# A change to a kernel

A Trainium2 kernel in raw Bass. Each change is traced through the code before it is run; then its result is given, and at the end why.

## The inputs

The reference program's inputs, by name, type and shape:

~~~text
x: float32 [8, 64, 512]
ctx_2048: float32 [8, 1601, 512]
mask_BxS2_bk0: bool [8, 1601]
L0_attn_w_qkv: float32 [512, 1536]
L0_attn_w_out: float32 [512, 512]
L0_ffn_router_w: float32 [64, 512]
L0_ffn_gate_up_proj: float32 [64, 256, 512]
L0_ffn_down_proj: float32 [64, 512, 128]
L0_ffn_shared_gate_w: float32 [128, 512]
L0_ffn_shared_up_w: float32 [128, 512]
L0_ffn_shared_down_w: float32 [512, 128]
L0_ffn_shared_expert_gate_w: float32 [1, 512]
~~~

## The kernel

This version passes the check below. Parts that the changes do not touch are left out, as marked.

~~~python
from contextlib import ExitStack
import concourse.bass as bass
from concourse import mybir
ALU = mybir.AluOpType
ACT = mybir.ActivationFunctionType
F32 = mybir.dt.float32
F32R = mybir.dt.float32r
BF16 = mybir.dt.bfloat16
U8 = mybir.dt.uint8
I32 = mybir.dt.int32
AX_X = mybir.AxisListType.X
P = 128
S = 64
HB = P // S
# ... lines 15 to 17 left out
def build_program(nc, x, ctx_both, mask, consts, w_qkv, w_out, w_router, w_shared, w_expert, out, tokens, rows):
    T, D = x.shape
    NT = T // P
    KD = D // P
    B = T // S
    NCH = ctx_both.shape[0] // B
    FEW = 4
    NCONST = consts.shape[1]
    HEADS, DH = 16, D // 16
    RG = P // DH
    NG = HEADS // RG
    E = w_expert.shape[0]
    I = P
    SC_CTX = float(D) ** -0.5
# ... lines 32 to 35 left out
    TOP = 8
# ... lines 37 to 43 left out
    WE = KD * 2 * I + D
    assert E % GROUP == 0 and GROUP % RING == 0 and RING % GB == 0 and RING % EB == 0 and TOP * T <= NONE
    with ExitStack() as st:
        def sb(name, shape, dt=F32):
            return st.enter_context(nc.sbuf_tensor(name, shape, dt))
        def sem(name):
            return st.enter_context(nc.semaphore(name))
        bank = st.enter_context(nc.psum_tensor("bank", [P, 8, 512], F32))
        ident = sb("ident", [P, P])
        xt = sb("xt", [P, NT, D])
        xn = sb("xn", [P, NT, D])
# ... lines 55 to 76 left out
        sgate = sb("sgate", [P, NT])
        tri_p = sb("tri_p", [P, P], BF16)
        ones = sb("ones", [P, P], BF16)
        ident_b = sb("ident_b", [P, P], BF16)
        rank_rows = sb("rank_rows", [E + 1, E], BF16)
        chosenT = sb("chosenT", [E + 1, NT, P], BF16)
        const, cast = sem("const"), sem("cast")
# ... lines 84 to 90 stand in the diff
        xT_done, xT_ready = sem("xT_done"), sem("xT_ready")
        LN_STEPS = 2 * NT + 2
        def norm_stats(j):
            nc.vector.bn_stats(stats[:, j], xt[:, j]).then_inc(ln_step, 1)
        def norm_tiles(vec, h):
            base = LN_STEPS * h
            vec.wait_ge(ln_step, base + NT)
# ... lines 98 to 100 left out
            nc.vector.tensor_scalar(var[:], mv[:, :, 1], EPS, None, ALU.add).then_inc(ln_step, 1)
# ... lines 102 to 104 left out
            for j in range(NT):
                nc.vector.tensor_scalar(xn[:, j], xt[:, j], mv[:, j, 0:1], rstd[:, j:j + 1],
                                        ALU.subtract, ALU.mult).then_inc(xn_ready, 1)
# ... lines 108 to 125 left out
        with ExitStack() as ph:
            def sbp(name, shape, dt=F32):
                return ph.enter_context(nc.sbuf_tensor(name, shape, dt))
            semp = sem
            BC = B * NCH
            REST = NCH - FEW
            cset = HB * FEW * 2 * D
            assert (cset + REST * 2 * D) <= LATE * WE
            cbuf = [sbp("cbuf", [P, cset])[:].rearrange("p (h c n) -> p h c n", h=HB, c=FEW),
                    flat[:, 0:cset].rearrange("p (h c n) -> p h c n", h=HB, c=FEW)]
            crest = flat[:, cset:cset + REST * 2 * D].rearrange("p (c n) -> p c n", c=REST)
            prob = sbp("prob", [P, 2, FEW * P])
            probT = sbp("probT", [P, 2, FEW, P])
            prest = sbp("prest", [P, REST * P])
            prestT = sbp("prestT", [P, REST, P])
            kc = sbp("kc", [BC, NCONST])
            k_before, k_same = kc[:, 0:BC], kc[:, BC:2 * BC]
            k_place = kc[:, 2 * BC:3 * BC]
# ... lines 144 to 149 stand in the diff
            mneg = sbp("mneg", [BC, P], BF16)
            kept = sbp("kept", [BC, 1])
            keptp = sbp("keptp", [BC, P])
            before = sbp("before", [BC, 2])
            place = sbp("place", [BC, 4])
            sel = sbp("sel", [BC, BC])
# ... lines 156 to 161 stand in the diff
            nmax = sbp("nmax", [P, NT])
            rsum = sbp("rsum", [P, NT, 2])
            rall = sbp("rall", [P, NT])
            rinv = sbp("rinv", [P, NT])
# ... lines 166 to 178 stand in the diff
            x1_ready = semp("x1_ready")
            r_load = [semp(f"r_load{j}") for j in range(NT)]
            r_scores = [semp(f"r_scores{j}") for j in range(NT)]
            r_max = [semp(f"r_max{j}") for j in range(NT)]
            r_exp = [semp(f"r_exp{j}") for j in range(NT)]
            r_pT = [semp(f"r_pT{j}") for j in range(NT)]
            r_copied = [semp(f"r_copied{j}") for j in range(NT)]
            r_pv = [semp(f"r_pv{j}") for j in range(NT)]
            def further(eng, counts, j):
                return eng.If(counts[j] > FEW)
# ... lines 189 to 201 stand in the diff
                        if turn:
                            sp.wait_ge(r_scores[j] if turn <= HB else r_pv[j], turn if turn <= HB else turn - HB)
                        half = turn % HB
                        for c in range(FEW, NCH):
                            r = sp.value_load(order[0:1, (HB * j + half) * NCH + c:(HB * j + half) * NCH + c + 1],
                                              min_val=0, max_val=BC - 1)
                            sp.dma_start(crest[:, c - FEW], ctx_both[bass.ds(r, 1)].rearrange("a p n -> p (a n)")
                                         ).then_inc(r_load[j], 16)
                    sp.wait_ge(r_pv[j], HB)
            with nc.Block() as block:
                @block.sync
                def _(sp):
                    sp.dma_start(mrow[:], mask).then_inc(ld_mask, 16)
                    sp.dma_start(kc[:], consts).then_inc(ld_mask, 16)
                    for t in range(NT):
# ... lines 217 to 233 stand in the diff
                    sp.dma_start(wqkv_sb[:, KD // 2:KD], w_qkv[:, KD // 2:KD]).then_inc(ld_w, 16)
                    load_further(sp, counts, NT - 1)
                @block.gpsimd
                def _(pool):
                    nc.gpsimd.memset(ident[:], 0.0).then_inc(zeroed, 1)
                    nc.gpsimd.memset(rsum[:], 0.0).then_inc(zeroed, 1)
# ... lines 240 to 262 stand in the diff
                    norm_roots(act, 0)
                    copy_turned(act, 0, 2)
                    counts = load_counts(act)
                    act.wait_ge(zeroed, 2)
                    for j in range(NT):
                        b = j % 2
                        act.wait_ge(nmax_ready, j + 1)
# ... lines 270 to 284 left out
                        if j >= 2:
                            act.wait_ge(pv_done, j - 1)
                        nc.scalar.activation(probT[:, b], bank[:, 5].rearrange("p (c q) -> p c q", c=FEW),
                                             ACT.Copy).then_inc(pT_copied, 1)
                @block.vector
                def _(vec):
                    vec.wait_ge(ld_mask, 32)
# ... lines 292 to 297 stand in the diff
                        ins.then_inc(place_step, 1)
                        vec.wait_ge(place_step, n[0])
                    vec.wait_ge(before_done, 1)
                    chain(nc.vector.tensor_copy(before[:], bank[0:BC, 4, 0:2]))
                    chain(nc.vector.tensor_tensor(place[:, 0:1], before[:, 1:2], k_chunk, ALU.add))
# ... lines 303 to 308 stand in the diff
                    vec.wait_ge(sel_ready, 1)
                    vec.wait_ge(order_done, 1)
# ... lines 311 to 316 stand in the diff
                    for j in range(NT):
                        norm_stats(j)
                    norm_tiles(vec, 0)
                    nc.vector.tensor_scalar(mneg[:], mrow[:], -1.0, DROPPED, ALU.add, ALU.mult
                                            ).then_inc(selw_ready, 1)
                    nc.vector.tensor_copy(selb[:], sel[:]).then_inc(selw_ready, 1)
# ... lines 323 to 329 stand in the diff
                        nc.vector.tensor_reduce(rmax[:, j, 0:1], bank[:, b], AX_X, ALU.max).then_inc(max_ready, 1)
                        vec.wait_ge(max_ready, j + 1)
                        with further(vec, counts, j):
                            vec.wait_ge(r_scores[j], HB)
                            nc.vector.tensor_reduce(rmax[:, j, 1:2], bank[:, 2:5].rearrange("p b n -> p (b n)")[:, 0:REST * P],
                                                    AX_X, ALU.max).then_inc(r_max[j], 1)
# ... lines 336 to 339 left out
                        nc.vector.tensor_scalar(nmax[:, j:j + 1], rmax[:, j, 0:1], -SC_CTX, None,
                                                ALU.mult).then_inc(nmax_ready, 1)
                    def readout(j):
# ... lines 343 to 345 left out
                        nc.vector.tensor_reduce(rall[:, j:j + 1], rsum[:, j], AX_X, ALU.add).then_inc(gain_ready, 1)
# ... lines 347 to 349 left out
                        nc.vector.tensor_tensor(gain[:, j:j + 1], rinv[:, j:j + 1], anyv[:, j:j + 1],
                                                ALU.mult).then_inc(gain_ready, 1)
                        vec.wait_ge(gain_ready, 3 * j + 3)
                        vec.wait_ge(pv_done, j + 1)
                        nc.vector.scalar_tensor_tensor(out=xt[:, j], in0=bank[:, 6 + j % 2], scalar=gain[:, j:j + 1],
                                                       in1=xt[:, j], op0=ALU.mult, op1=ALU.add).then_inc(x1_ready, 1)
# ... lines 356 to 360 left out
                            maxima(j + 1)
                        readout(j)
                @block.tensor
                def _(pe):
                    pe.wait_ge(ld_mask, 32)
                    pe.wait_ge(kept_ready, 1)
# ... lines 367 to 381 stand in the diff
                        return (selw[:, b, c] if c < FEW
                                else selb[:, b * NCH + c:b * NCH + c + 1].broadcast_to([BC, S]))
                    def chunk_scores(out_ap, j, half, c, cols):
                        b = HB * j + half
                        for k in range(KD):
                            nc.tensor.matmul(out_ap, xT[:, k, b * S:(b + 1) * S], cols[:, k * P:(k + 1) * P],
                                             start=(k == 0), stop=False)
                        return nc.tensor.matmul(out_ap, chosen(b, c), mneg[:], start=False, stop=True)
# ... lines 390 to 397 stand in the diff
                                    b = HB * j + half
                                    nc.tensor.matmul(bank[half * S:(half + 1) * S, j % 2, c * P:(c + 1) * P],
                                                     xT[:, k, b * S:(b + 1) * S],
                                                     cbuf[j % 2][:, half, c, k * P:(k + 1) * P],
                                                     start=(k == 0), stop=False)
                            for half in range(HB):
                                ins = nc.tensor.matmul(bank[half * S:(half + 1) * S, j % 2, c * P:(c + 1) * P],
                                                       chosen(HB * j + half, c), mneg[:], start=False, stop=True)
                                if c == FEW - 1:
                                    ins.then_inc(scores_done, 1)
                    def further_scores(j):
                        with further(pe, counts, j):
                            for half in range(HB):
                                pe.wait_ge(r_load[j], 16 * REST * (half + 1))
                                for c in range(REST):
                                    ins = chunk_scores(bank[half * S:(half + 1) * S, 2 + c // 4, (c % 4) * P:(c % 4 + 1) * P],
                                                       j, half, FEW + c, crest[:, c])
                                ins.then_inc(r_scores[j], 1)
                    def sum_chunk(j, half, pt, rws, start, stop):
                        return nc.tensor.matmul(bank[half * S:(half + 1) * S, 6 + j % 2], pt[:, half * S:(half + 1) * S],
                                                rws, start=start, stop=stop)
                    def attend(j):
# ... lines 420 to 431 left out
                                                              prest[:, c * P:(c + 1) * P], ident[:])
                                ins.then_inc(r_pT[j], 1)
                            pe.wait_ge(r_copied[j], -(-REST // 4))
                        if j:
                            pe.wait_ge(pT_copied, j)
                        for c in range(FEW):
# ... lines 438 to 445 stand in the diff
                                pe.wait_ge(r_load[j], 16 * REST * (HB + half + 1))
                                for c in range(REST):
                                    ins = sum_chunk(j, half, prestT[:, c], crest[:, c, D:2 * D], False, False)
                                ins.then_inc(r_pv[j], 1)
                            pe.wait_ge(r_pv[j], HB)
                        for c in range(1, FEW):
                            for half in range(HB):
                                ins = sum_chunk(j, half, probT[:, j % 2, c], cbuf[j % 2][:, half, c, D:2 * D],
                                                False, c == FEW - 1)
# ... lines 455 to 461 left out
        with ExitStack() as ph:
            def sbp(name, shape, dt=F32):
                return ph.enter_context(nc.sbuf_tensor(name, shape, dt))
            semp = sem
            qkT = sbp("qkT", [P, 2 * NG, T])
            v = sbp("v", [P, NT, D])
            vswap = sbp("vswap", [P, NT, D])
            sc = sbp("sc", [P, 2, HEADS, S])
            pT = sbp("pT", [P, 2, HEADS // 2, P])
            o = xn
            wout_sb = sbp("wout_sb", [P, KD, D])
            oT = xT
            hmax = sbp("hmax", [P, NT, HEADS])
            hsum = sbp("hsum", [P, NT, HEADS])
            hinv = sbp("hinv", [P, NT, HEADS])
            ci = sbp("ci", [P, SL], I32)
            cp = sbp("cp", [P, 1], I32)
# ... lines 479 to 481 left out
            hs_done, hs_read = semp("hs_done"), semp("hs_read")
# ... lines 483 to 488 left out
            with nc.Block() as block:
                @block.sync
                def _(sp):
# ... lines 492 to 500 left out
                    for half in range(HB):
                        sp.wait_ge(v_ready, NT)
                        lo, hi = half * S, (1 - half) * S
                        sp.dma_start(vswap[lo:lo + S], v[hi:hi + S]).then_inc(vswap_ready, 16)
                    sp.wait_ge(qk_done, 2 * NG)
# ... lines 506 to 512 left out
                def _(pool):
                    nc.gpsimd.iota(ci[:], pattern=[[1, SL]], base=1, channel_multiplier=0).then_inc(const, 1)
                    nc.gpsimd.iota(cp[:], pattern=[[0, 1]], base=0, channel_multiplier=1).then_inc(const, 1)
# ... lines 516 to 523 left out
                    for t, rows_, cols in ((tri_p, P, P), (rank_rows, E, E)):
                        nc.gpsimd.affine_select(out=t[0:rows_], in_=t[0:rows_], compare_op=ALU.is_gt, fill=0.0, base=0,
                                                pattern=[[1, cols]], channel_multiplier=-1).then_inc(const, 1)
                    nc.gpsimd.affine_select(out=ident_b[:], in_=ident_b[:], compare_op=ALU.not_equal, fill=1.0,
                                            base=0, pattern=[[-1, P]], channel_multiplier=1).then_inc(const, 1)
                @block.vector
                def _(vec):
# ... lines 531 to 533 left out
                    nc.vector.tensor_scalar(below1[:], ci[:, 0:OVER], float(SL), None, ALU.mult).then_inc(cast, 1)
                    nc.vector.tensor_copy(info[:, :, :, 0], cp[:].unsqueeze(1).broadcast_to([P, NT, E])).then_inc(cast, 1)
                    for t in range(NT):
                        vec.wait_ge(v_done, t + 1)
                        nc.vector.tensor_copy(v[:, t], bank[:, 4 + t]).then_inc(v_ready, 1)
                    def softmax(j):
                        buf = sc[:, j % 2]
                        vec.wait_ge(hs_done, j + 1)
                        if j >= 2:
                            vec.wait_ge(hpT_done, 2 * (j - 1))
# ... lines 544 to 550 stand in the diff
                        nc.vector.tensor_tensor(buf, buf, hmax[:, j].unsqueeze(2).broadcast_to([P, HEADS, S]),
                                                ALU.subtract).then_inc(sub_ready, 1)
                    def finish(j):
                        vec.wait_ge(hexp_ready, j + 1)
                        nc.vector.tensor_reduce(hsum[:, j], sc[:, j % 2], AX_X, ALU.add).then_inc(hsum_ready, 1)
                        vec.wait_ge(hsum_ready, j + 1)
                        nc.vector.reciprocal(hinv[:, j], hsum[:, j]).then_inc(hinv_ready, 1)
                        vec.wait_ge(hinv_ready, j + 1)
                        vec.wait_ge(ho_done, j + 1)
                        for hh in range(2):
                            ov = o[:, j].rearrange("p (gp hh r d) -> p hh r gp d", gp=NG // 2, hh=2, r=RG)[:, hh]
                            iv = hinv[:, j].rearrange("p (r gp hh) -> p hh r gp", r=RG, hh=2)[:, hh]
                            nc.vector.tensor_tensor(
                                ov, bank[:, 6 + hh, 0:HEADS // 2 * DH].rearrange("p (r gp d) -> p r gp d", r=RG, gp=NG // 2),
                                iv.unsqueeze(3).broadcast_to([P, RG, NG // 2, DH]), ALU.mult).then_inc(o_ready, 1)
# ... lines 566 to 570 left out
                    def norm_ffn(j):
                        vec.wait_ge(y_done, j + 1)
                        nc.vector.tensor_tensor(xt[:, j], bank[:, 4 + j], xt[:, j], ALU.add).then_inc(x2_ready, 1)
# ... lines 574 to 578 left out
                        nc.vector.tensor_scalar(var[:, j:j + 1], mv[:, j, 1:2], EPS, None, ALU.add).then_inc(ln_step, 1)
# ... lines 580 to 582 left out
                        nc.vector.tensor_scalar(xn[:, j], xt[:, j], mv[:, j, 0:1], rstd[:, j:j + 1],
                                                ALU.subtract, ALU.mult).then_inc(xn_ready, 1)
                    def choose(j):
# ... lines 586 to 589 left out
                        nc.vector.tensor_scalar(nl[:, j:j + 1], top8[:, j, 0:1], -1.0, None, ALU.mult).then_inc(nl_ready, 1)
# ... lines 591 to 605 left out
                def _(act):
                    norm_roots(act, 1)
                    copy_turned(act, 1, 2)
                    for g in range(2 * NG):
# ... lines 610 to 641 left out
                def _(pe):
                    turn_tiles(pe, 1, 2)
                    pe.wait_ge(ld_w, 16 * 2)
                    for t in range(NT):
                        pe.wait_ge(xT_ready, NT + t + 1)
                        for k in range(KD):
                            ins = nc.tensor.matmul(bank[:, 4 + t], xT[:, k, t * P:(t + 1) * P],
                                                   wqkv_sb[:, k, 2 * D:3 * D], start=(k == 0), stop=(k == KD - 1))
                        ins.then_inc(v_done, 1)
                    for g in range(2 * NG):
# ... lines 652 to 657 left out
                    def scores(j):
                        if j == 0:
                            pe.wait_ge(qk_ready, 2 * NG)
                        else:
                            pe.wait_ge(hs_read, j)
                        for g in range(NG):
                            for r in range(RG):
                                rows = slice(r * DH, (r + 1) * DH)
                                for half in range(HB):
                                    tok = slice((HB * j + half) * S, (HB * j + half + 1) * S)
                                    ins = nc.tensor.matmul(bank[half * S:(half + 1) * S, r, g * S:(g + 1) * S],
                                                           qkT[rows, g, tok], qkT[rows, NG + g, tok],
                                                           start=True, stop=True, tile_position=(r * DH, half * S))
                        ins.then_inc(hs_done, 1)
                    def attend(j):
# ... lines 673 to 684 left out
                        pe.wait_ge(vswap_ready, 16 * HB)
                        if j:
                            pe.wait_ge(o_ready, 2 * j)
                        for n in range(2):
                            pe.wait_ge(hpT_copied, 2 * j + n + 1)
                            for c in range(4):
                                tp = 4 * n + c
                                r, gp = tp // (NG // 2), tp % (NG // 2)
                                for hh in range(2):
                                    h = RG * (2 * gp + hh) + r
                                    for half in range(HB):
                                        vv = v if half == hh else vswap
                                        ins = nc.tensor.matmul(
                                            bank[half * S:(half + 1) * S, 6 + hh, tp * DH:(tp + 1) * DH],
                                            pT[hh * S:(hh + 1) * S, j % 2, tp, half * S:(half + 1) * S],
                                            vv[hh * S:(hh + 1) * S, j, h * DH:(h + 1) * DH],
                                            start=True, stop=True, tile_position=(hh * S, half * S))
# ... lines 702 to 707 left out
                    pe.wait_ge(hs_read, NT)
# ... lines 709 to 749 left out
        early.close()
        posp = sb("posp", [P, NT, E])
        gathered = sb("gathered", [P, GB, D])
        ssil = sb("ssil", [P, T])
        over_e = sb("over_e", [1, OVER], I32)
        over_more = sb("over_more", [1, 1], I32)
        over_slot = sb("over_slot", [P, OVER])
        sh_gu, sh_sil = sem("sh_gu"), sem("sh_sil")
        with ExitStack() as ph:
            def sbp(name, shape, dt=F32):
                return ph.enter_context(nc.sbuf_tensor(name, shape, dt))
# ... lines 761 to 773 left out
            idx = sbp("idx", [SL, GROUP, 2], I32)
# ... lines 775 to 778 left out
            dn_hi, dn_lo = sbp("dn_hi", [P, DB, D], F32R), sbp("dn_lo", [P, DB, D], F32R)
            eo = sbp("eo", [SL, RING // 2, D])
            part = flat[:, 0:NT * TOP * D].rearrange("p (k t d) -> p k t d", t=NT, k=TOP)
# ... lines 782 to 803 left out
            def at_least(eng, s, v):
                if not isinstance(v, int) or v > 0:
                    eng.wait_ge(s, v)
# ... lines 807 to 820 left out
            def one(n):
                return slice(n, n + 1) if isinstance(n, int) else bass.ds(n, 1)
            def column(eng, q, m):
                e = expert(item(q, m))
                if e is None:
                    return one(eng.value_load(over_e[0:1, 0:1], min_val=0, max_val=E - 1))
                return one(e)
            def pick_slots(b, col):
                return nc.vector.tensor_tensor(pick[:, b], slot1[:].unsqueeze(1).broadcast_to([P, NT, SL]),
                                               posp[:, :, col].broadcast_to([P, NT, SL]), ALU.is_equal)
            def pick_over(b, o, col):
                return nc.vector.scalar_tensor_tensor(
                    out=pick[:, b], in0=slot1[:].unsqueeze(1).broadcast_to([P, NT, SL]), scalar=over_slot[:, o],
                    in1=posp[:, :, col].broadcast_to([P, NT, SL]), op0=ALU.add, op1=ALU.is_equal)
# ... lines 835 to 840 left out
            def slot_numbers(u, at, done):
                return nc.vector.tensor_scalar(idx[:, u], bank[0:SL, 7, at + 1:at + 3], bank[0:SL, 7, at:at + 1],
                                               float(NONE), ALU.add, ALU.add).then_inc(done, 1)
            def gather(b, u, slots):
                return nc.gpsimd.indirect_dma_start(
                    gathered[0:slots, b], None, tokens, bass.IndirectOffsetOnAxis(ap=idx[0:slots, u, 0:1], axis=0),
                    bounds_check=T - 1, oob_is_err=False)
            def scatter(b, u, slots):
                return nc.gpsimd.indirect_dma_start(
                    rows, bass.IndirectOffsetOnAxis(ap=idx[0:slots, u, 1:2], axis=0), eo[0:slots, b], None,
                    bounds_check=TOP * T - 1, oob_is_err=False)
            def move(what, b, u, done):
                nc.gpsimd.sem_inc(pool_steps, 1)
                what(b, u, SL).then_inc(done, 16)
# ... lines 855 to 861 left out
            def place(q, m):
                return last[:, item(q, m) - PIPED + LAST] if of_last(q, m) else places[:, m % GROUP]
            def wait_loaded(eng, q, m):
                if of_last(q, m):
                    eng.wait_ge(ld_wf, 16 * (3 + LAST))
                else:
                    eng.wait_ge(ld_e[m % RING], loads(q, m) * 16 + 16)
# ... lines 869 to 895 left out
            def overflow_items(eng, step, after=None):
                eng.wait_ge(route_ready, 3)
                more = eng.value_load(over_more[0:1, 0:1], min_val=0, max_val=OVER - 1)
                with eng.If(more > 0):
                    step(1)
                    with eng.If(more > 1):
                        with eng.Fori(2, more + 1) as o:
# ... lines 903 to 905 left out
            def groups(eng, step):
                for m in range(FRONT - 5, GROUP):
                    step(0, m)
                with eng.Fori(1, E // GROUP - 1) as q:
# ... lines 910 to 913 left out
            with nc.Block() as block:
                @block.sync
                def _(sp):
                    def ov_step(o):
                        e = sp.value_load(over_e[0:1, one(o)], min_val=0, max_val=E - 1)
                        sp.wait_ge(ov_picked, o)
                        sp.dma_start(ov_w, w_expert[bass.ds(e, 1)].rearrange("a p n -> p (a n)")).then_inc(ov_load, 16)
                    overflow_items(sp, ov_step)
                    def load(q, m, e):
                        sp.wait_ge(eo_done, item(q, m) - GROUP + 1)
                        sp.wait_ge(ld_e[m % RING], loads(q, m) * 16)
                        sp.dma_start(place(q, m), w_expert[e].rearrange("a p n -> p (a n)")
# ... lines 926 to 931 left out
                    rows_of = rows.rearrange("(k t p) d -> k p t d", k=TOP, t=NT)
                    sp.wait_ge(eo_done, PIPED - TOP)
                    for k in range(TOP):
# ... lines 935 to 937 left out
                        if k < TOP - 1:
                            sp.dma_start(part[:, k], rows_of[k]).then_inc(rank_loads(k)[0], 16)
                    sp.wait_ge(eo_done, PIPED)
                    for h in range(2):
                        half = slice(h * HALF, (h + 1) * HALF)
                        sp.dma_start(part[:, TOP - 1, half], rows_of[TOP - 1, :, half]).then_inc(ld_last[h], 16)
# ... lines 944 to 948 left out
                def _(pool):
# ... lines 950 to 984 left out
                def _(vec):
                    def ov_step(o):
                        e = vec.value_load(over_e[0:1, one(o)], min_val=0, max_val=E - 1)
                        at_least(vec, ov_stored, o * 16 - 16)
                        pick_over(2, one(o), bass.ds(e, 1)).then_inc(ov_picked, 1)
# ... lines 990 to 995 left out
                        nc.vector.tensor_tensor(hid[:, 0], sil[:, 0], bank[:, 2, SL:2 * SL], ALU.mult).then_inc(ov_hid, 1)
# ... lines 997 to 1011 left out
                    def positions():
                        vec.wait_ge(route_done, PLACES)
                        nc.vector.scalar_tensor_tensor(
                            out=posp[:], in0=bank[:, 0, 0:NT * E].rearrange("p (t e) -> p t e", t=NT), scalar=1.0,
                            in1=chosen_b[:], op0=ALU.add, op1=ALU.mult).then_inc(route_step, 1)
                        vec.wait_ge(route_step, 1)
                    def over_counts():
# ... lines 1019 to 1024 left out
                        nc.vector.tensor_reduce(ovn[:], ovc[:], AX_X, ALU.add).then_inc(route_step, 1)
                        vec.wait_ge(route_step, 4)
                        nc.vector.tensor_copy(ovb[:], ovn[:, 0:1].broadcast_to([E, P])).then_inc(ovb_ready, 1)
                    def over_ends():
                        vec.wait_ge(route_done, ENDS)
                        nc.vector.tensor_scalar(ends[:], bank[0:E, 4, 2:3], float(SL), float(SL), ALU.mult, ALU.add
                                                ).then_inc(route_step, 1)
                        nc.vector.tensor_scalar(over_more[:], bank[0:1, 4, 4:5], 1.0, -1.0, ALU.max, ALU.add
# ... lines 1033 to 1035 left out
                    def over_items():
# ... lines 1037 to 1039 left out
                        nc.vector.scalar_tensor_tensor(out=over_slot[:], in0=bank[:, 5, 64:64 + OVER], scalar=-float(SL),
                                                       in1=below1[:], op0=ALU.mult, op1=ALU.add).then_inc(route_ready, 1)
                    def shared_hidden():
                        vec.wait_ge(sh_sil, 1)
                        vec.wait_ge(sh_gu, 2)
                        nc.vector.tensor_tensor(shid[:], ssil[:], bank[:, 3], ALU.mult).then_inc(sh_hid, 1)
                    def weight_part(i):
                        if i == 0:
                            nc.vector.tensor_tensor(lexp[:], lexp[:], chosen_b[:], ALU.mult).then_inc(w_step, 1)
                            vec.wait_ge(turned_ready, 3)
                            for t in range(NT):
                                nc.vector.tensor_scalar(ranks[:, t], ranks[:, t], (NONE - t * P) / T, None, ALU.add
                                                        ).then_inc(w_step, 1)
                        elif i <= TOP:
                            k, done = i - 1, NT + 1 + 2 * (i - 1)
                            vec.wait_ge(w_step, done)
                            nc.vector.scalar_tensor_tensor(out=part_w[:], in0=ranks[:], scalar=float(k), in1=lexp[:],
                                                           op0=ALU.is_equal, op1=ALU.mult).then_inc(w_step, 1)
                            vec.wait_ge(w_step, done + 1)
                            nc.vector.tensor_reduce(weight[:, :, k], part_w[:], AX_X, ALU.add).then_inc(w_step, 1)
                        else:
                            done = NT + 1 + 2 * TOP
                            vec.wait_ge(w_step, done)
                            nc.vector.tensor_reduce(wsum[:], weight[:], AX_X, ALU.add).then_inc(w_step, 1)
# ... lines 1064 to 1066 left out
                            nc.vector.tensor_tensor(weight[:], weight[:], winv[:].unsqueeze(2).broadcast_to([P, NT, TOP]),
                                                    ALU.mult).then_inc(w_step, 1)
                    def add_shared(t):
                        vec.wait_ge(sh_out, t + 1)
                        nc.vector.scalar_tensor_tensor(out=xt[:, t], in0=bank[:, SH_BANK[t]], scalar=sgate[:, t:t + 1],
                                                       in1=xt[:, t], op0=ALU.mult, op1=ALU.add).then_inc(sh_added, 1)
                    def add_rank(i):
# ... lines 1074 to 1076 left out
                        for t in range(NT):
# ... lines 1078 to 1081 left out
                            nc.vector.scalar_tensor_tensor(out=xt[:, t], in0=part[:, k, t], scalar=weight[:, t, k:k + 1],
                                                           in1=xt[:, t], op0=ALU.mult, op1=ALU.add).then_inc(ranked, 1)
# ... lines 1084 to 1097 left out
                    def step(q, m):
                        if exists(q, m):
# ... lines 1100 to 1102 left out
                            nc.vector.tensor_tensor(hid[:, u % 2], sil[:, u % 2], bank[:, 2 + u % 2, SL:2 * SL],
                                                    ALU.mult).then_inc(hid_ready, 1)
# ... lines 1105 to 1109 left out
                        if exists(q, m + 1):
                            n, u = item(q, m + 1), (m + 1) % GROUP
                            vec.wait_ge(dn_hi_ready, n + 1)
                            nc.vector.tensor_tensor(dn_lo[:, u % DB], down_w(place(q, m + 1)), dn_hi[:, u % DB], ALU.subtract
# ... lines 1114 to 1126 left out
                    for t in range(NT):
                        vec.wait_ge(ranked, (len(DVE_RANKS) - 1) * NT + t + 1)
                        vec.wait_ge(y_done2, t + 1)
                        nc.vector.tensor_tensor(xt[:, t], xt[:, t], bank[:, SUM_BANK[t]], ALU.add).then_inc(y_ready, 1)
                @block.scalar
                def _(act):
# ... lines 1133 to 1154 left out
                    def step(q, m):
                        if exists(q, m + 1):
# ... lines 1157 to 1159 left out
                            nc.scalar.activation(dn_hi[:, u % DB], down_w(place(q, m + 1)), ACT.Copy).then_inc(dn_hi_ready, 1)
# ... lines 1161 to 1180 left out
                def _(pe):
# ... lines 1182 to 1189 left out
                    def ov_step(o):
                        e = pe.value_load(over_e[0:1, one(o)], min_val=0, max_val=E - 1)
                        pe.wait_ge(sh_sil, 1)
                        pe.wait_ge(ov_picked, o)
                        index_products(2, bass.ds(e, 1), OV_AT).then_inc(ov_idx_done, 1)
# ... lines 1195 to 1206 left out
                    def sum_rank(t, i):
                        return nc.tensor.matmul(bank[:, SUM_BANK[t]], diag[:, i * NT + t], part[:, PE_RANKS[i], t],
# ... lines 1209 to 1247 left out
                    def step(q, m):
                        if exists(q, m):
# ... lines 1250 to 1257 left out
                            gate_up(u % 2, place(q, m)).then_inc(gu_done, 1)
# ... lines 1259 to 1292 left out
def kernel(**inputs):
    import numpy as np
    import concourse.bacc as bacc
    from concourse.bass_utils import run_bass_kernel_spmd
    a = {k: np.asarray(v) for k, v in inputs.items()}
    x = a["x"].reshape(-1, a["x"].shape[-1])
    D = x.shape[1]
    KD = D // P
    ctx = a["ctx_2048"]
    B, L, _ = ctx.shape
    NCH = -(-L // P)
    rows = np.zeros((B, NCH * P, D), ctx.dtype)
    rows[:, :L] = ctx
    rows = rows.reshape(B * NCH, P, D)
    cols = rows.reshape(B * NCH, P, KD, P).transpose(0, 3, 2, 1).reshape(B * NCH, P, KD * P)
    mask = np.zeros((B, NCH * P), np.bool_)
    mask[:, :L] = a["mask_BxS2_bk0"]
    bi, ci = np.divmod(np.arange(B * NCH), NCH)
    same = bi[:, None] == bi[None, :]
    consts = np.concatenate([
        same & (ci[:, None] < ci[None, :]),
        same,
        np.where(same, ci[None, :], -1),
# ... lines 1316 to 1321 stand in the diff
    def by_k(w):
        return w.reshape(KD, P, -1).transpose(1, 0, 2)
    def gated(gate_up, down):
        lead = gate_up.shape[:-2]
        g = gate_up.reshape(*lead, 2, P, KD, P)
        n = len(lead)
        g = g.transpose(*range(n), n + 3, n + 2, n, n + 1).reshape(*lead, P, KD * 2 * P)
        return np.concatenate([g, np.swapaxes(down, -1, -2)], axis=-1)
    arrays = {
        "x": x, "ctx_both": np.concatenate([cols, rows], axis=2), "mask": mask.reshape(B * NCH, P), "consts": consts,
        "w_qkv": by_k(a["L0_attn_w_qkv"]), "w_out": by_k(a["L0_attn_w_out"]),
        "w_router": by_k(np.concatenate([a["L0_ffn_router_w"], a["L0_ffn_shared_expert_gate_w"]], axis=0).T),
        "w_shared": gated(np.concatenate([a["L0_ffn_shared_gate_w"], a["L0_ffn_shared_up_w"]], axis=0),
# ... lines 1335 to 1339 left out
    for name, arr in arrays.items():
        arr = np.ascontiguousarray(arr)
# ... lines 1342 to 1345 left out
    args.append(nc.dram_tensor("rows", (8 * x.shape[0], D), F32, kind="Internal").ap())
# ... lines 1347 to 1349 left out
~~~

## The check

Each version is built for the chip and then run in the instruction-level simulator with its race detector on. The run must end, and the outputs must be finite and agree with the reference within bounds. A version can fail by a data race, a semaphore race, a deadlock, NaN or inf, wrong values, a read of memory that it has not written, or a refusal by the build. The simulator fills memory that was never written with NaN and refuses most reads of bytes that still belong to an earlier tile.

## Change 1, to the kernel above

~~~diff
--- before.py
+++ after.py
@@ -84,7 +84,7 @@
         logit_done, chosen_ready = sem("logit_done"), sem("chosen_ready")
         step, nl_ready, lexp_ready = sem("step"), sem("nl_ready"), sem("lexp_ready")
         early = ExitStack()
-        causal = early.enter_context(nc.sbuf_tensor("causal", [P, HEADS, S], F32))
+        causal = early.enter_context(nc.sbuf_tensor("causal", [P, NT, S], F32))
         LATE = GROUP - 3 * D * KD // WE
         wqkv_sb = flat[:, LATE * WE:GROUP * WE].rearrange("p (k n) -> p k n", k=KD)
         ln_step, std_ready, xn_ready = sem("ln_step"), sem("std_ready"), sem("xn_ready")
@@ -144,6 +144,7 @@
             k_half = kc[:, 3 * BC:3 * BC + P]
             k_pair = kc[:, 3 * BC + P:3 * BC + P + NT]
             k_batch = kc[:, 3 * BC + P + NT:3 * BC + P + NT + B]
+            k_index = kc[:, NCONST - 2 - P:NCONST - 2]
             k_row = kc[:, NCONST - 2:NCONST - 1]
             k_chunk = kc[:, NCONST - 1:NCONST]
             mrow = sbp("mrow", [BC, P], U8)
@@ -156,6 +157,8 @@
             selb = sbp("selb", [BC, BC], BF16)
             selw = sbp("selw", [BC, B, FEW, S], BF16)
             order = sbp("order", [1, BC], I32)
+            first_row = sbp("first_row", [BC, 2, P])
+            ctx_row = sbp("ctx_row", [P, 2, BC], I32)
             more_n = sbp("more_n", [1, NT], I32)
             anyv = sbp("anyv", [P, NT])
             rmax = sbp("rmax", [P, NT, 2])
@@ -166,13 +169,17 @@
             gain = sbp("gain", [P, NT])
             ld_x, ld_mask = semp("ld_x"), semp("ld_mask")
             ld_w, ld_wf = sem("ld_w"), sem("ld_wf")
-            ld_cols = [[semp(f"ld_cols{b}_{half}") for half in range(HB)] for b in range(2)]
-            ld_rows = [[semp(f"ld_rows{b}_{half}") for half in range(HB)] for b in range(2)]
+            SURE = FEW // 2
+            AWAY = 2.0 ** 17
+            ctx_rows = ctx_both.rearrange("c p (two d) -> (c p two) d", two=2)
+            ld_sure = [[semp(f"ld_sure_{what}{b}") for b in range(2)] for what in ("cols", "rows")]
+            ld_kept = [[semp(f"ld_kept_{what}{b}") for b in range(2)] for what in ("cols", "rows")]
             ident_ready, zeroed = semp("ident_ready"), semp("zeroed")
             causal_ready = semp("causal_ready")
             kept_ready, kept_copies, before_done = semp("kept_ready"), semp("kept_copies"), semp("before_done")
             place_step, sel_ready, selw_ready = semp("place_step"), semp("sel_ready"), semp("selw_ready")
             order_done, order_ready = semp("order_done"), semp("order_ready")
+            rows_done = semp("rows_done")
             scores_done, max_ready, nmax_ready = semp("scores_done"), semp("max_ready"), semp("nmax_ready")
             exp_ready, pT_done, pT_copied = semp("exp_ready"), semp("pT_done"), semp("pT_copied")
             pv_done, rinv_ready, gain_ready = semp("pv_done"), semp("rinv_ready"), semp("gain_ready")
@@ -189,13 +196,25 @@
             def load_counts(eng):
                 eng.wait_ge(order_ready, 2)
                 return [eng.value_load(more_n[0:1, j:j + 1], min_val=0, max_val=NCH) for j in range(NT)]
-            def load_chunks(eng, j, half, part):
-                for c in range(FEW):
-                    n = (HB * j + half) * NCH + c
-                    r = eng.value_load(order[0:1, n:n + 1], min_val=0, max_val=BC - 1)
-                    eng.dma_start(cbuf[j % 2][:, half, c, part * D:(part + 1) * D],
-                                  ctx_both[bass.ds(r, 1), :, part * D:(part + 1) * D].rearrange("a p n -> p (a n)")
-                                  ).then_inc((ld_rows if part else ld_cols)[j % 2][half], 16)
+            def load_sure(sp, j, part):
+                for c in range(SURE):
+                    for half in range(HB):
+                        n = (HB * j + half) * NCH + c
+                        r = sp.value_load(order[0:1, n:n + 1], min_val=0, max_val=BC - 1)
+                        sp.dma_start(cbuf[j % 2][:, half, c, part * D:(part + 1) * D],
+                                     ctx_both[bass.ds(r, 1), :, part * D:(part + 1) * D].rearrange("a p n -> p (a n)")
+                                     ).then_inc(ld_sure[part][j % 2], 16)
+            def load_kept(j, part):
+                for c in range(SURE, FEW):
+                    for half in range(HB):
+                        n = (HB * j + half) * NCH + c
+                        nc.gpsimd.indirect_dma_start(
+                            cbuf[j % 2][:, half, c, part * D:(part + 1) * D], None, ctx_rows,
+                            bass.IndirectOffsetOnAxis(ap=ctx_row[:, part, n:n + 1], axis=0),
+                            bounds_check=2 * BC * P - 1, oob_is_err=False).then_inc(ld_kept[part][j % 2], 16)
+            def wait_chunks(pe, j, part):
+                pe.wait_ge(ld_sure[part][j % 2], 16 * SURE * HB * (j // 2 + 1))
+                pe.wait_ge(ld_kept[part][j % 2], 16 * (FEW - SURE) * HB * (j // 2 + 1))
             def load_further(sp, counts, j):
                 with further(sp, counts, j):
                     for turn in range(2 * HB):
@@ -217,17 +236,17 @@
                         sp.dma_start(xt[:, t], x[t * P:(t + 1) * P]).then_inc(ld_x, 16)
                     sp.dma_start(wqkv_sb[:, 0:KD // 2], w_qkv[:, 0:KD // 2]).then_inc(ld_w, 16)
                     sp.wait_ge(order_ready, 2)
-                    load_chunks(sp, 0, 0, 0)
+                    load_sure(sp, 0, 0)
                     for j in range(NT):
                         if j == 1:
                             counts = load_counts(sp)
                         if j + 1 < NT:
                             if j >= 1:
                                 sp.wait_ge(scores_done, HB * j)
-                            load_chunks(sp, j + 1, 0, 0)
+                            load_sure(sp, j + 1, 0)
                         if j >= 2:
                             sp.wait_ge(pv_done, j - 1)
-                        load_chunks(sp, j, 0, 1)
+                        load_sure(sp, j, 1)
                         if j:
                             load_further(sp, counts, j - 1)
                     sp.wait_ge(scores_done, HB * NT)
@@ -240,23 +259,29 @@
                     pool.wait_ge(zeroed, 1)
                     nc.gpsimd.affine_select(out=ident[:], in_=ident[:], compare_op=ALU.not_equal, fill=1.0,
                                             base=0, pattern=[[-1, P]], channel_multiplier=1).then_inc(ident_ready, 1)
-                    pool.wait_ge(order_ready, 2)
-                    load_chunks(pool, 0, 1, 0)
+                    for b in range(2):
+                        nc.gpsimd.memset(cbuf[b][:, :, SURE:FEW], 0.0).then_inc(zeroed, 1)
+                    pool.wait_ge(zeroed, 4)
+                    pool.wait_ge(order_ready, 3)
+                    load_kept(0, 0)
                     for j in range(NT):
                         if j + 1 < NT:
                             if j >= 1:
                                 pool.wait_ge(scores_done, HB * j)
-                            load_chunks(pool, j + 1, 1, 0)
+                            load_kept(j + 1, 0)
                         if j >= 2:
                             pool.wait_ge(pv_done, j - 1)
-                        load_chunks(pool, j, 1, 1)
+                        load_kept(j, 1)
+                    for part in range(2):
+                        for b in range(2):
+                            pool.wait_ge(ld_kept[part][b], 16 * (FEW - SURE) * HB * (NT // 2))
                     for half in range(HB):
                         nc.gpsimd.memset(causal[half * S:(half + 1) * S], 0.0).then_inc(zeroed, 1)
-                        pool.wait_ge(zeroed, half + 3)
+                        pool.wait_ge(zeroed, half + 5)
                         nc.gpsimd.affine_select(out=causal[half * S:(half + 1) * S],
                                                 in_=causal[half * S:(half + 1) * S],
                                                 compare_op=ALU.is_ge, fill=-NEG_CAUSAL, base=0,
-                                                pattern=[[0, HEADS], [-1, S]],
+                                                pattern=[[0, NT], [-1, S]],
                                                 channel_multiplier=1).then_inc(causal_ready, 1)
                 @block.scalar
                 def _(act):
@@ -292,6 +317,8 @@
                     nc.vector.tensor_reduce(kept[:], mrow[:], AX_X, ALU.max).then_inc(kept_ready, 1)
                     vec.wait_ge(kept_ready, 1)
                     nc.vector.tensor_scalar(keptp[:], k_half, kept[:, 0:1], None, ALU.mult).then_inc(kept_copies, 1)
+                    nc.vector.tensor_scalar(first_row[:, 1], mrow[:], -AWAY, AWAY + 1.0, ALU.mult, ALU.add
+                                            ).then_inc(kept_copies, 1)
                     n = [0]
                     def chain(ins):
                         n[0] += 1
@@ -303,6 +330,11 @@
                     chain(nc.vector.scalar_tensor_tensor(out=place[:, 1:2], in0=before[:, 0:1], scalar=-2.0,
                                                          in1=place[:, 0:1], op0=ALU.mult, op1=ALU.add))
                     chain(nc.vector.tensor_scalar(place[:, 2:3], kept[:], -1.0, 1.0, ALU.mult, ALU.add))
+                    vec.wait_ge(kept_copies, 2)
+                    nc.vector.scalar_tensor_tensor(out=first_row[:, 1], in0=first_row[:, 1], scalar=1.0, in1=k_index,
+                                                   op0=ALU.mult, op1=ALU.add).then_inc(kept_copies, 1)
+                    nc.vector.scalar_tensor_tensor(out=first_row[:, 0], in0=place[:, 2:3].broadcast_to([BC, P]), scalar=AWAY,
+                                                   in1=k_index, op0=ALU.mult, op1=ALU.add).then_inc(kept_copies, 1)
                     chain(nc.vector.scalar_tensor_tensor(out=place[:, 3:4], in0=place[:, 1:2], scalar=place[:, 2:3],
                                                          in1=before[:, 0:1], op0=ALU.mult, op1=ALU.add))
                     nc.vector.tensor_scalar(sel[:], k_place, place[:, 3:4], None, ALU.is_equal).then_inc(sel_ready, 1)
@@ -311,6 +343,9 @@
                     nc.vector.tensor_copy(order[:], bank[0:1, 4, 0:BC]).then_inc(order_ready, 1)
                     nc.vector.tensor_reduce(more_n[:], bank[0:1, 4, BC:BC + B].rearrange("o (j h) -> o j h", h=HB),
                                             AX_X, ALU.max).then_inc(order_ready, 1)
+                    vec.wait_ge(rows_done, 1)
+                    nc.vector.tensor_copy(ctx_row[:], bank[:, 5, 0:2 * BC].rearrange("p (t n) -> p t n", t=2)
+                                          ).then_inc(order_ready, 1)
                     nc.vector.tensor_scalar(anyv[:], bank[:, 4, BC + B:BC + B + NT], 1.0, None, ALU.min
                                             ).then_inc(order_ready, 1)
                     vec.wait_ge(ld_x, 16 * NT)
@@ -323,7 +358,7 @@
                     nc.vector.tensor_copy(selw[:], sel[:].rearrange("r (b c) -> r b c", b=B)[:, :, 0:FEW].unsqueeze(3)
                                           .broadcast_to([BC, B, FEW, S])).then_inc(selw_ready, 1)
                     counts = load_counts(vec)
-                    vec.wait_ge(order_ready, 3)
+                    vec.wait_ge(order_ready, 4)
                     def maxima(j):
                         b = j % 2
                         vec.wait_ge(scores_done, HB * (j + 1))
@@ -367,15 +402,19 @@
                     nc.tensor.matmul(bank[0:BC, 4, 0:1], k_before, kept[:], start=True, stop=True)
                     nc.tensor.matmul(bank[0:BC, 4, 1:2], k_same, kept[:], start=True, stop=True).then_inc(before_done, 1)
                     pe.wait_ge(sel_ready, 1)
-                    pe.wait_ge(kept_copies, 1)
+                    pe.wait_ge(kept_copies, 4)
                     nc.tensor.matmul(bank[0:1, 4, 0:BC], k_row, sel[:], start=True, stop=True)
                     nc.tensor.matmul(bank[0:1, 4, BC:BC + B], kept[:], k_batch, start=True, stop=True)
                     nc.tensor.matmul(bank[:, 4, BC + B:BC + B + NT], keptp[:], k_pair, start=True, stop=True
                                      ).then_inc(order_done, 1)
+                    for part in range(2):
+                        ins = nc.tensor.matmul(bank[:, 5, part * BC:(part + 1) * BC], first_row[:, part], sel[:],
+                                               start=True, stop=True)
+                    ins.then_inc(rows_done, 1)
                     pe.wait_ge(ident_ready, 1)
                     turn_tiles(pe, 0, 2)
                     counts = load_counts(pe)
-                    pe.wait_ge(order_ready, 3)
+                    pe.wait_ge(order_ready, 4)
                     pe.wait_ge(xT_ready, NT)
                     pe.wait_ge(selw_ready, 3)
                     def chosen(b, c):
@@ -390,8 +429,7 @@
                     def scores(j):
                         if j >= 2:
                             pe.wait_ge(exp_ready, j - 1)
-                        for half in range(HB):
-                            pe.wait_ge(ld_cols[j % 2][half], 16 * FEW * (j // 2 + 1))
+                        wait_chunks(pe, j, 0)
                         for c in range(FEW):
                             for k in range(KD):
                                 for half in range(HB):
@@ -438,8 +476,8 @@
                             ins = nc.tensor.transpose(bank[:, 5, c * P:(c + 1) * P], prob[:, j % 2, c * P:(c + 1) * P], ident[:])
                         ins.then_inc(pT_done, 1)
                         pe.wait_ge(pT_copied, j + 1)
+                        wait_chunks(pe, j, 1)
                         for half in range(HB):
-                            pe.wait_ge(ld_rows[j % 2][half], 16 * FEW * (j // 2 + 1))
                             sum_chunk(j, half, probT[:, j % 2, 0], cbuf[j % 2][:, half, 0, D:2 * D], True, False)
                         with further(pe, counts, j):
                             for half in range(HB):
@@ -544,7 +582,7 @@
                         nc.vector.scalar_tensor_tensor(
                             out=buf.rearrange("p (r g) k -> p r g k", r=RG),
                             in0=bank[:, 0:4, 0:NG * S].rearrange("p r (g k) -> p r g k", g=NG), scalar=SC_HEAD,
-                            in1=causal[:].rearrange("p (r g) k -> p r g k", r=RG), op0=ALU.mult, op1=ALU.add).then_inc(hs_read, 1)
+                            in1=causal[:].unsqueeze(1).broadcast_to([P, RG, NG, S]), op0=ALU.mult, op1=ALU.add).then_inc(hs_read, 1)
                         vec.wait_ge(hs_read, j + 1)
                         nc.vector.tensor_reduce(hmax[:, j], buf, AX_X, ALU.max).then_inc(hmax_ready, 1)
                         vec.wait_ge(hmax_ready, j + 1)
@@ -1316,6 +1354,7 @@
         (bi[:, None] % HB) == (np.arange(P)[None, :] // S),
         (bi[:, None] // HB) == np.arange(B // HB)[None, :],
         bi[:, None] == np.arange(B)[None, :],
+        2 * (P * np.arange(B * NCH)[:, None] + np.arange(P)[None, :]),
         np.arange(B * NCH)[:, None],
         ci[:, None],
     ], axis=1).astype(np.float32)
~~~

### Trace

1. Hunks in order.
   - `causal` becomes `[P, NT, S]`.
   - `k_index` is a new slice of `kc`.
   - `first_row` and `ctx_row` are new SBUF tensors.
   - `ld_cols`/`ld_rows` become `ld_sure`/`ld_kept`; `SURE`, `AWAY`, `ctx_rows` and `rows_done` are new.
   - `load_chunks` splits into `load_sure` (SP, chunks 0-1, both halves) and `load_kept` (Pool, indirect, chunks 2-3), with `wait_chunks` on PE.
   - The SP calls are renamed.
   - Pool gains two memsets of `cbuf`, waits on `zeroed` 4 and `order_ready` 3, a final wait on `ld_kept`, and `zeroed` moves to `half + 5`.
   - Vector gains three writes of `first_row` and one of `ctx_row`; its `order_ready` wait becomes 4.
   - PE waits for `kept_copies` 4, gains two matmuls into bank 5, and its `order_ready` wait becomes 4.
   - `scores` and `attend` use `wait_chunks`.
   - Softmax broadcasts `causal`, and the host adds P columns.

2. Shapes. `bank[:, 6 + j % 2]` is combined with `xt[:, j]`, so D = 512, KD = 4, DH = 32, RG = 4, NG = 4. `shid` takes `ssil` `[P, T]` with `bank[:, 3]`, so T = 512, NT = 4, B = 8. Is the broadcast of `causal` legal? `[P,4,64]` goes to `[P,1,4,64]` and then `[P,4,4,64]`, which needs NT = NG, and both are 4. The free dims are a zero step of 4, then 4 by 64 contiguous, no more than `in0`'s r, g, k. `in0` is PSUM and `in1` is SBUF, so only one input comes from PSUM. The causal value depends only on partition and k, so sharing it over r keeps the value.

3. Does `k_index` name the right columns? The host order ends batch (B columns), index (P), row (1), chunk (1). The batch slice ends at 3·BC+P+NT+B = NCONST−2−P, where the new slice begins. `kc` comes from the `consts` DMA, covered by `ld_mask` 32.

4. Index values. `ctx_rows` flattens `[c, p, two, d]`, so row 2(128c+p)+part holds part `part`. Part 0: `place[:,2:3]` = 1−kept, giving 2(128r+p) for a kept chunk and 131072 more otherwise. Part 1: a mask of 1 gives −131072+131073+index = index+1; a mask of 0 gives 131073+index. BC is at most 128 as a partition count, so the limit 2·BC·P−1 is at most 32767 and every away value exceeds it. Sums stay under 2^24, exact in fp32.

5. Vector order. `keptp` brings `kept_copies` to 1 and the mask form to 2. `vec.wait_ge(kept_copies, 2)` stands before the in-place add that reads `first_row[:, 1]`. `place[:, 2:3]` was written through `chain`, which waits on `place_step`. The two adds bring the count to 4. PE's wait for 4 can complete, since nothing between them waits on a later PE product: `before_done` comes earlier on PE. All SBUF inputs start at partition 0, so the quadrant hazard in the Trainium skill's VectorE page does not arise.

6. Matmul: `first_row[:, part]` is `[BC, P]` and `sel` is `[BC, BC]`, so the output is `[P, BC]`. Columns `0:2*BC` are at most 256 of bank 5. Does the second `start=True` harm the first result? The Trainium skill's PSUM page says it clears bits and not data, and neither group accumulates further. Vector may read bank 4 after `order_done` while PE writes bank 5; those banks differ.

7. Reuse of bank 5. `ctx_row` is read from it at `order_ready` 3, and `attend` writes it after PE's wait for 4. `turn_tiles(pe, 0, 2)` runs before that wait and its bank list is left out. The normalised tiles it turns are produced by Vector after `vec.wait_ge(rows_done, 1)` and the copy, but the exact wait inside is unseen. Bank 4 with `anyv` stands in the same position.

8. `order_ready` counts: order 1, `more_n` 2, `ctx_row` 3, `anyv` 4, all on Vector in queue order. SP and `load_counts` need 2, Pool needs 3 for `ctx_row`, PE and Vector need 4. Each threshold covers the data read.

9. Pool start. The `zeroed` increments are ident 1, rsum 2, cbuf[0] 3, cbuf[1] 4. `pool.wait_ge(zeroed, 4)` precedes the first gather, so the memset and DMA writes are ordered. Activation's wait for 2 still falls on rsum. Half 0 of causal makes 5 and waits 5; half 1 makes 6 and waits 6. `load_sure` writes chunks 0-1, disjoint from the memset's 2-3. `crest` begins at `cset`, beyond `cbuf[1]`.

10. First, middle and last loads. Each (j, part) issues 2·2 = 4 DMAs, 64 counts, on each of sure and kept. j=0 part 0 has PE waiting for 64. j=2 part 0 is issued at loop j=1 after `scores_done` 2, and scores(0) has by then waited for its 64; PE then waits for 128. j=3 is issued after `scores_done` 4 and uses index 1, whose earlier user was j=1. Rows of j=2 are issued after `pv_done` 1, and of j=3 after `pv_done` 2. So no two generations share a semaphore in flight. Pool's last waits are 16·2·2·2 = 128 on each, exactly the total.

11. Does SP taking both halves create a cycle? At j=1 SP waits for `scores_done` 2, loads cols 2 and rows 1, then `load_further(0)`. Attend(0) needs rows 0, issued at loop j=0; scores(1) needs cols 1, issued there too. At j=2 the wait is `scores_done` 4 and `pv_done` 1, satisfied from earlier loads. No new wait points back.

12. Skipped gathers leave zeros for j=0,1 and the rows of j−2 for j=2,3. Is old data harmful? A skipped column set belongs to a wholly dropped chunk, and every slot adds `chosen(...)` times `mneg`; a skipped row belongs to a masked key. Both are finite, and the exponential of a dropped score vanishes beside a kept one. Where a batch keeps nothing, `anyv` is 0 and `gain` cancels the finite sum. The value of `DROPPED` is left out. The first two trips could have met NaN bytes, but step 9's memsets cover all of `SURE:FEW` in both buffers.

13. The indirect form (out, None, source, `IndirectOffsetOnAxis` on axis 0, bounds) matches `gather`, with a `[P,1]` I32 index and a `[P, D]` target. `sel` is a permutation within each batch, so every index column has one source.

14. Moved wait: `wait_chunks(pe, j, 1)` precedes all `sum_chunk` reads, both halves and c = 1..3. `wait_chunks(pe, j, 0)` precedes all cols reads.

15. Space: `causal` saves 3072 bytes. The additions are 512 for `kc`, 1024 for `first_row` and 8·BC ≤ 1024 for `ctx_row`, 2560 at most, so the first phase does not grow.

16. Weighing. No fault appears. The riskiest new access is the read of possibly skipped `cbuf` chunks by the score and sum matmuls, closed by `nc.gpsimd.memset(cbuf[b][:, :, SURE:FEW], 0.0)` with `pool.wait_ge(zeroed, 4)`. What remains is the unseen bank list of `turn_tiles` and how the build treats the new indirect loads. The forecast is a pass.

Verdict before the run: it passes the check (chance of passing: 84 in 100).

### Result

The version passed the check. It also gave the right result on a Trainium2 chip.

## Why change 1 passed

A near version failed with a data race:

~~~text
RaceCondition: Serialization hazard (Pool instruction with Q7 core 4 reading SBUF partitions 64-79 then Pool instruction with Q7 core 0 reading SBUF partitions 64-79): the earlier instruction completes at semaphore $130 >= 128 and engine Pool has only waited for $130 >= 64 when the current instruction issues; two Q7 cores both reading, or both writing, the same 16 SBUF partitions at the same time can corrupt data and hang the Pool engine (seen on trn2 hardware). Make the Pool engine wait for the earlier instruction's completion before it issues the current one.
Earlier instruction:
[cut]
~~~

From that version to this one:

~~~diff
--- before.py
+++ after.py
@@ -273,4 +273,7 @@
                             pool.wait_ge(pv_done, j - 1)
                         load_kept(j, 1)
+                    for part in range(2):
+                        for b in range(2):
+                            pool.wait_ge(ld_kept[part][b], 16 * (FEW - SURE) * HB * (NT // 2))
                     for half in range(HB):
                         nc.gpsimd.memset(causal[half * S:(half + 1) * S], 0.0).then_inc(zeroed, 1)
~~~

The easiest place to break was the hand-over on Pool from the new gathers to the causal mask. `load_kept` issues gathers over all 128 partitions, so core 4 serves partitions 64-79. With half = 1, `affine_select` on `causal[half * S:(half + 1) * S]` starts at partition 64, where core 0 serves 64-79. The message gives the rule: two Q7 cores both reading, or both writing, the same 16 partitions need the earlier instruction's completion first.

The passing version has `pool.wait_ge(ld_kept[part][b], 16 * (FEW - SURE) * HB * (NT // 2))`, which is 128, before the mask loop. All four semaphores end at 128. Without it, Pool's knowledge comes only through PE: `scores_done` 4 and `pv_done` 2 imply the loads of j = 0 and 1, which is 64 on each, and the cols of j = 2, so three of the four stay at 64. That matches the message's "completes at semaphore $130 >= 128" and "only waited for $130 >= 64".

The pair is cut off. Both sides read, so likely it is a gather of j = 2 or 3 reading its indices in `ctx_row` and the half = 1 `affine_select` reading `causal`. The waits on `zeroed` say nothing of the gathers.

The trace in hindsight. The forecast was right. Steps 9 to 12 carried it: the memset before the gathers, the generations of 64 and 128, and the finite leftovers. Step 10 recounted the final Pool waits correctly ("exactly the total") but gave them no purpose. No step looked at the change of start partition from 0 to 64 between the gathers and the mask, so the hazard that the near version hits was left unclosed, and step 16 ranked the skipped `cbuf` chunks as riskiest instead. Step 7 rested on the left-out bank list of `turn_tiles`, and step 12 on the unseen `DROPPED`; the pass settles both for the tested inputs. It also settles the doubt in step 16 about how the build takes the new indirect loads.

To carry over. When gathers are added to the Pool queue ahead of a Pool instruction whose operand starts at another partition, map the Q7 cores of both and check that a wait of Pool, its own or one on PE's semaphores that implies it, or an explicit drain covers the full count of the last gathers.
